# A change to a kernel

A Trainium2 kernel in raw Bass for eight cores. Each change is traced through the code before it is run; then its result is given, and at the end why.

## The inputs

From the reference program:

~~~python
kernel_name = 'mk_decoder_postln_d2_seqx_r8_97d042'
~~~

The reference program's inputs, by name, type and shape, before any split over the cores:

~~~text
x: float32 [32, 100, 256]
ctx_512: float32 [32, 1444, 64]
L0_attn_Wq: float32 [256, 256]
L0_attn_bq: float32 [256]
L0_attn_Wk: float32 [256, 256]
L0_attn_bk: float32 [256]
L0_attn_Wv: float32 [256, 256]
L0_attn_bv: float32 [256]
L0_attn_Wo: float32 [256, 256]
L0_attn_bo: float32 [256]
L0_xattn_Wq: float32 [256, 256]
L0_xattn_Wkv_expand: float32 [512, 64]
L0_xattn_Wout: float32 [256, 256]
L0_ffn_W1: float32 [1024, 256]
L0_ffn_W2: float32 [256, 1024]
L1_attn_w_norm: float32 [256]
L1_attn_w_qkv: float32 [384, 256]
L1_attn_w_out: float32 [256, 256]
L1_xattn_Wq: float32 [2048, 256]
L1_xattn_w_kc_q: float32 [16, 128, 192]
L1_xattn_w_kc_kv: float32 [16, 128, 64]
L1_xattn_W_qr: float32 [16, 192, 64]
L1_xattn_W_kr: float32 [16, 64, 64]
L1_xattn_Wo: float32 [256, 2048]
L1_ffn_w_gate: float32 [1024, 256]
L1_ffn_w_up: float32 [1024, 256]
L1_ffn_w_down: float32 [256, 1024]
~~~

## The kernel

This version passes the check below. Parts that the changes do not touch are left out, as marked.

~~~python
from contextlib import ExitStack
import numpy as np
import concourse.bass as bass
from concourse import mybir
F32 = mybir.dt.float32
F16 = mybir.dt.float16
BF16 = mybir.dt.bfloat16
ALU = mybir.AluOpType
ACT = mybir.ActivationFunctionType
AX = mybir.AxisListType
P = 128
CORES = 8
BY_BATCH = ("x", "ctx_512")
SLOTS = 4
HALF = SLOTS // 2
D = 256
DC = D // P
FF = 1024
FC = FF // P
LAT = 64
# ... lines 21 to 28 left out
EPS = 1e-5
MAGIC = 12582912.0
QMAX, QMIN = 32767.0, -32768.0
ACT_SCALE = 0.1
PART1 = 4 * HD1
NEG = -1.0e30
HPB = 4
VROWS = P // HPB
SUM_ROW = HD0
NPIECE = 3
WSCALE = 64.0
UH = 4
UNITS = HX // UH
PAIRS = NCH // 2
# ... lines 43 to 71 stand in the diff
            taken += 1
LATE = [stage for group in GROUPS[len(GROUPS) - LAG:] for stage in group]
def chunk_keys(c):
    return KP if c < LASTK else KP - 1
def chunk_at(c):
    return c * KP if c < LASTK else LASTK * KP + (c - LASTK) * (KP - 1)
def shape_constants(T):
    ident = np.eye(P, dtype=np.float32)
    causal = np.where(np.tril(np.ones((T, T), bool)), 0.0, NEG).astype(np.float32)
    def heads_of_rows(width):
        return (np.arange(P)[:, None] // width == np.arange(P // width)[None, :]).astype(np.float32)
# ... lines 83 to 102 left out
def decoder_kernel(nc, a):
    B, T, _ = a["x"].shape
# ... lines 105 to 107 left out
    with ExitStack() as ctx:
        def sb(name, shape, dt=F32):
            return ctx.enter_context(nc.sbuf_tensor(name, shape, dt))
        sems = {}
        def sem(name):
            if name not in sems:
                sems[name] = ctx.enter_context(nc.semaphore(name))
            return sems[name]
# ... lines 116 to 119 left out
        ones = sb("ones", [P, P])
# ... lines 121 to 136 left out
        w_a0 = {k: w_a0_all[:, n] for n, k in enumerate(("Wq", "Wk", "Wv", "Wo"))}
# ... lines 138 to 142 left out
        w_f0a = sb("f0_W1", [P, DC, FF])
        w_f0b = sb("f0_W2", [P, FC, D])
        w_norm = sb("w_norm_sb", [T, D])
        NQKV = (H1 + 2 * KV1) * HD1
        w_qkv_i = sb("w_qkv_i", [P, DC, NQKV], BF16)
        w_out_i = sb("w_out_i", [P, DC, D], BF16)
        w_f1g, w_f1d = w_f0a, w_f0b
# ... lines 150 to 154 left out
        def per_pair(name, shape, dt=F32):
            rooms = [sb(f"{name}{n}", [shape[0], HALF, *shape[1:]], dt) for n in range(SLOTS // HALF)]
            return rooms, [rooms[j // HALF][:, j % HALF] for j in range(SLOTS)]
# ... lines 158 to 179 left out
        hid_pair, hid = per_pair("hid", [P, FC, T])
        hid_room = [b[:].rearrange("p f t -> p (f t)") for b in hid]
        w_room = out_w[:].rearrange("p h e -> p (h e)")
        w_qkv, w_out = [w_room[:, at:at + DC * width].rearrange("p (c e) -> p c e", c=DC)
                        for at, width in ((0, NQKV), (DC * NQKV, D))]
        quant = per_slot("quant", [T, D], BF16)
        quantT = per_slot("quantT", [P, DC, T], BF16)
        qkv = [b[0:T, 0:NQKV] for b in hid_room]
        rot = [b[0:T, NQKV:NQKV + (H1 + KV1) * HD1] for b in hid_room]
# ... lines 189 to 195 left out
        normed = attn
# ... lines 197 to 218 left out
        wstat = sb("wstat", [P, 8])
        wtmp = fhid[:].rearrange("p s q -> p (s q)")[:, 0:DC * NQKV].rearrange("p (c e) -> p c e", c=DC)
        room = [prob_ring[:, 2 * i:2 * i + 2, :, :].rearrange("p i s q -> p (i s q)") for i in range(2)]
        used = [0]
        def part(rows, *shape):
            n = int(np.prod(shape))
            at = used[0]
            used[0] += n
            views = [r[0:rows, at:at + n] for r in room]
# ... lines 228 to 239 left out
        psum = ctx.enter_context(nc.psum_tensor("psum", [P, 8, 512], F32))
# ... lines 241 to 244 left out
        front_bank = [psum[:, b, :] for b in (0, 5, 6, 7)]
# ... lines 246 to 254 left out
                    (w_out, a["L1_attn_w_out"].rearrange("(c p) e -> p c e", p=P))]
        x0_loads = [(w_x0kv, a["L0_xattn_Wkv_expand"]),
                    (w_x0q, a["L0_xattn_Wq"].rearrange("(c p) e -> p c e", p=P)),
                    (w_x0o, a["L0_xattn_Wout"].rearrange("(c p) e -> p c e", p=P))]
        f0_loads = [(w_f0a, a["L0_ffn_W1"].rearrange("(c p) e -> p c e", p=P)),
                    (w_f0b, a["L0_ffn_W2"].rearrange("(c p) e -> p c e", p=P))]
        rotary_loads = [(cosx, a["cosx"]), (sinx, a["sinx"]), (cos1, a["cos1"]), (sin1, a["sin1"]),
                        (w_norm, a["L1_attn_w_norm"].to_broadcast([T, D]))]
        gate_up_loads = [(w[:, c, :], a[name].rearrange("(c p) e -> p c e", p=P)[:, c, :])
                         for w, name in ((w_f1g, "L1_ffn_w_gate"), (w_f1u, "L1_ffn_w_up")) for c in range(DC)]
        late_loads = [(w_f1d[:], a["L1_ffn_w_down"].rearrange("(c p) e -> p c e", p=P))]
# ... lines 266 to 272 stand in the diff
                       and (stage in PREP_STAGES or stage[0] == "a1" and stage[2] in ("scores", "turn"))]
        assert len(prep_points) == 3 * HX
        PREPARE = {point: n for n, point in enumerate(prep_points)}
        SPLITS = 2 * DC * 2
        SPLIT_IN = {(("a1", r, "scores"), SLOTS - 1): r for r in range(H1 // HPB)}
        assert len(SPLIT_IN) == SPLITS
        def split_piece(n):
            which, c, half = n // (2 * DC), n // 2 % DC, n % 2
            lo, hi = half * FF // 2, (half + 1) * FF // 2
            return [w_f1s[which][low][:, c, lo:hi] for low in range(2)] + [(w_f1g, w_f1u)[which][:, c, lo:hi]]
        LATE_AFTER = 2
        def half_sem(name, j):
            return sem(f"{name}_{'ab'[j // HALF]}")
        def need(eng, name, j, r=0, R=1):
            eng.wait_ge(sem(name), j * R + r + 1)
# ... lines 288 to 291 left out
        def need_round(eng, name, j, r, R):
            eng.wait_ge(half_sem(name, j), r * HALF + j % HALF + 1)
        FILL = {"x0_pause": 1, "oT1": 1, "ln3": 1, "normed": 2, "quant_x": 3, "quant_xT": 1, "qkv1": 1, "rope": 2, "low1": 3,
                "qT1": 1, "kT1": 1, "kT1_pause": 4, "quant_o": 3, "out_a1": 2}
# ... lines 296 to 300 left out
        def early_bank(n):
            return psum[:, EARLY_BANKS[n % len(EARLY_BANKS)], :]
        NORMS = ("ln1", "ln2", "ln3", "ln4")
        XNORMS = ("ln5", "final")
        def need_nth(eng, name, j, tag, tags):
            if tags is XNORMS:
                eng.wait_ge(sem(name), norm_order.index((tag, j, 0)) + 1)
            else:
                eng.wait_ge(half_sem(name, j), tags.index(tag) * HALF + j % HALF + 1)
        def norm_sem(name, j):
            return sem(name) if name.startswith("xnorm") else half_sem(name, j)
# ... lines 312 to 340 left out
        def unit_items(g):
# ... lines 342 to 361 left out
            if g in ROTATE_STEPS:
                items.append(("rotate", 0, HALF * 4 + ROTATE_STEPS.index(g)))
# ... lines 364 to 367 left out
        def opening():
            late = [[("front", j, stage) for stage in LATE] for j in range(HALF, SLOTS)]
# ... lines 370 to 382 left out
        numbers = {x: n for n, x in enumerate(x for x in ITEMS if x[0] in USES and x[:2] != ("turn", 0))}
        BY_ACT = ("row",)
        act_count = {x: n + 1 for n, x in enumerate(x for x in numbers if x[0] in BY_ACT)}
        dve_count = {x: n + 1 for n, x in enumerate(x for x in numbers if x[0] not in BY_ACT)}
# ... lines 387 to 392 left out
        before, last_in, bank_of, first_use = {}, {}, {}, {}
# ... lines 394 to 396 left out
        before[FIRST_QUERY], first_use[FIRST_QUERY], bank_of[FIRST_QUERY] = [], [], SCORE[:1]
        for at, item in enumerate(ITEMS):
            if item == FIRST_QUERY:
                continue
            if item in numbers and item not in bank_of or item[0] in BEGINS:
                free = [b for b in WORK if b != held and (at > switch or b not in LATE_BANKS)]
# ... lines 403 to 411 left out
        def work_bank(item):
            banks = bank_of[item]
            return psum[:, banks[0]:banks[-1] + 1, :] if len(banks) > 1 else psum[:, banks[0], :]
        @block.sync
        def _(sp):
# ... lines 417 to 435 left out
            load(f0_loads, "f0_weights")
# ... lines 437 to 444 left out
            for h in range(2, HX):
                load_head(h)
                n = h - LATE_AFTER
                if n == 0:
                    for j in (HALF - 1, SLOTS - 1):
                        need(sp, "out_f0", j)
# ... lines 451 to 455 left out
            for j in range(1, SLOTS):
                need_round(sp, "a1_scores", j, H1 // HPB - 1, H1 // HPB)
# ... lines 458 to 473 left out
        def _(pe):
            def mm(out, lhsT, rhs, start=True, stop=True):
                return nc.tensor.matmul(out, lhsT, rhs, start=start, stop=stop)
            pe.wait_ge(sem("constants_set"), 1)
            filler = ones[:].bitcast(BF16)
            def warm(n):
                for _ in range(2 * n):
                    mm(psum[:, ACC, 0:2 * P], filler[:, 0:P], filler)
            warm(WARM)
            pe.wait_ge(sem("x_in"), 48)
            def fill(n):
                for _ in range(2 * n):
                    mm(psum[:, ACC, 0:2 * P], ident_b[:], filler)
            def prepare_head(n):
                h, third = divmod(n, 3)
                i = h % 2
                if third == 0:
                    pe.wait_ge(sem(f"head_weights{i}"), 16 * 3 * (h // 2 + 1))
                    for c in range(2):
                        last = mm(psum[0:QH, 1, c * LAT:(c + 1) * LAT], qrT_h[i][:, c * QH:(c + 1) * QH], krT_h[i])
                    last.then_inc(sem("qrkr"), 1)
                elif third == 1:
                    pe.wait_ge(sem("qrkr_sb"), h + 1)
                    for c in range(2):
                        last = mm(psum[0:KX, 1, 2 * LAT:3 * LAT], kcqT_h[i][:, c, :], qrkr[i][:, c, :], c == 0, c == 1)
                    last.then_inc(sem("cqk"), 1)
                else:
                    if h >= 1:
                        pe.wait_ge(sem("head_stored"), h)
                    if i == 0:
                        pe.wait_ge(sem("head_weights1"), 16 * 3 * (h // 2 + 1))
                        for n in range(2):
                            mm(psum[n * LAT:(n + 1) * LAT, 3, 0:D], kckv_h[n], woT_h[n])
                    pe.wait_ge(sem("cqk_sb"), h + 1)
                    for c in range(DC):
                        last = mm(psum[:, 3, D + c * LAT:D + (c + 1) * LAT], wq_h[i][:, c * P:(c + 1) * P], cqk[i])
# ... lines 510 to 515 left out
            def project(out, lhsT, rhs, chunks):
                for c in range(chunks):
                    last = mm(out, lhsT[:, c, :], rhs[:, c, :], c == 0, c == chunks - 1)
                return last
            def pair_major(out, w, pair, cols):
                for n, m in enumerate(cols):
                    for c in range(DC):
                        last = mm(out[:, n * HALF * T:(n + 1) * HALF * T], w[:, c, m * P:(m + 1) * P], xT_pair[pair][:, :, c, :],
                                  c == 0, c == DC - 1)
                return last
            def split_product(out, w, src):
                terms = [(c, low_w, low_x) for c in range(DC) for low_w, low_x in ((0, 0), (0, 1), (1, 0))]
                for n, (c, low_w, low_x) in enumerate(terms):
                    last = mm(out, w[low_w][c], src[:, c, low_x * T:(low_x + 1) * T], n == 0, n == len(terms) - 1)
                return last
            def attention_round(j, stage):
                tag, r, half = stage
                heads, groups, hd, picks = (H0, H0, HD0, picks0) if tag == "x0" else (H1, KV1, HD1, picks1)
                R = heads // HPB
                bank = front_bank[j]
                if half == "scores":
                    if r == 0:
                        need(pe, *(("x0_qT", j // HALF) if tag == "x0" else ("kT1_sb", j)))
                        need(pe, tag + "_v", j)
                    else:
                        need_round(pe, tag + "_outT", j, r - 1, R)
                    need_round(pe, tag + "_kblock", j, r, R)
                    mm(bank[0:T, 0:HPB * T], ident_b[0:T, 0:T], mask[:], True, False)
                    if tag == "x0":
                        last = mm(bank[0:T, 0:HPB * T], qT[j][:, r // (P // HD0 // HPB), :],
                                  kblock[j][:, r % 2, :, :], False, True)
                    else:
                        last = mm(bank[0:T, 0:HPB * T], qpartsT[j][:, r, :], kblock1[j][:, r % 2, :, :], False, True)
                    last.then_inc(half_sem(tag + "_scores", j), 1)
                elif half == "values":
                    need_round(pe, tag + "_exp", j, r, R)
                    if r > 0:
                        need_round(pe, tag + "_kept", j, r - 1, R)
                    for h in range(HPB):
                        last = mm(bank[h * VROWS:(h + 1) * VROWS, PVC:PVC + T], vaug[j][:, (r * HPB + h) * groups // heads, :],
                                  probsT[j][:, h, :])
                    last.then_inc(half_sem(tag + "_values", j), 1)
                else:
                    if half == "turn":
                        need_round(pe, tag + "_shifted", j, r, R)
# ... lines 561 to 563 left out
                    if r > 0:
                        need_round(pe, tag + "_outT", j, r - 1, R)
                        last = mm(bank[0:T, PVC:PVC + HPB * (hd + 1)], outT[j], picks[:].rearrange("p h d -> p (h d)"))
                    last.then_inc(half_sem(tag + "_turned", j), 1)
            def front(j, stage):
# ... lines 569 to 571 left out
                elif stage == "xT0":
                    mm(bank[0:LAT, DC * T:(DC + 1) * T], ctx_head[:, j, :], ident[0:T, 0:T])
                    flip(bank, xf[j]).then_inc(sem("xT0"), 1)
                elif stage == "qk0":
# ... lines 576 to 579 left out
                    pair_major(bank, w_a0["Wk" if j % HALF else "Wq"], j // HALF, range(DC)).then_inc(sem("qk0"), 1)
                elif stage == "v0":
                    if j % HALF == 0:
                        need(pe, "exp_relu", j)
                        pe.wait_ge(sem("a0_more"), 16 * len(a0_more_loads))
                        pair_major(bank, w_a0["Wv"], j // HALF, range(DC)).then_inc(sem("v0"), 1)
                elif stage == "kv_x0":
                    pe.wait_ge(sem("phi_v"), (j // HALF + 1) * DC)
                    pe.wait_ge(sem("x0_weights"), 16 * len(x0_loads))
                    for m in range(DC):
                        mm(bank[:, m * T:(m + 1) * T], w_x0kv[:, m * P:(m + 1) * P], ctx_headT[j][:])
                    mm(bank[0:T, DC * T:DC * T + D], ctx_headT[j][:], w_x0kv[:, D:2 * D]).then_inc(sem("kv_x0"), 1)
                elif stage == "out_a0":
                    need(pe, "context0", j)
                    need(pe, "x0_v", j)
                    mm(bank[0:T, 0:D], ones[0:1, 0:T], bo[0:1, :], True, False)
                    for c in range(DC):
                        last = mm(bank[0:T, 0:D], kv0[j][:, c, :], w_a0["Wo"][:, c, :], False, c == DC - 1)
# ... lines 598 to 601 left out
                elif stage == "q_x0":
                    if j % HALF == 0:
                        need(pe, "xT1_sb", j | 1)
                        pe.wait_ge(sem("tables"), 16 * len(table_loads))
                        pair_major(bank, w_x0q, j // HALF, range(DC)).then_inc(sem("q_x0"), 1)
                elif stage == "oT1":
                    need_round(pe, "x0_attn", j, H0 // HPB - 1, H0 // HPB)
                    flip(bank, attn[j]).then_inc(sem("oT1"), 1)
                elif stage == "out_x0":
                    need(pe, "oT1_sb", j)
                    project(bank[0:T, 0:D], xT[j], w_x0o, DC).then_inc(sem("out_x0"), 1)
# ... lines 613 to 627 stand in the diff
                elif stage == "quant_xT":
                    need(pe, "quant_x", j)
                    flip(bank.bitcast(BF16), quant[j], BF16).then_inc(sem("quant_xT"), 1)
                elif stage == "qkv1":
                    need(pe, "quant_xT_sb", j)
                    project(bank[0:T, 0:NQKV], quantT[j], w_qkv_i, DC).then_inc(sem("qkv1"), 1)
                elif stage in ("qT1", "kT1"):
                    need(pe, "low1", j)
                    if stage == "kT1":
                        need(pe, "qT1_sb", j)
# ... lines 638 to 648 left out
            def project_heads(out, j, first, end):
                released(pe, ("sums", j * UNITS + end * UNITS // (HX // 2) - 1, 0))
                for h in range(first, end):
                    last = mm(out[0:T, 0:D], ctxn[h // UH][:, h % UH * T:(h % UH + 1) * T], out_w[:, h, :],
                              h == 0, h == HX // 2 - 1)
                return last
            def project_down(out, j, first, end):
                pe.wait_ge(sem("late_weights"), 16 * len(late_loads))
                for c in range(first, end):
                    if c == first or c % HPB == 0:
                        released(pe, ("up", j, c // HPB))
                    last = mm(out[0:T, 0:D], fhid[:, c // HPB, c % HPB * T:(c % HPB + 1) * T], w_f1d[:, c, :],
                              c == 0, c == FC - 1)
                return last
            def turn_keys(out, j, k):
                for c in range(k * CPIECE, (k + 1) * CPIECE):
                    K, at = chunk_keys(c), chunk_at(c) - chunk_at(k * CPIECE)
                    last = nc.tensor.transpose(out[0:LAT, at:at + K], key[j][0:K, c, :], ident[0:K, 0:K])
# ... lines 667 to 678 left out
            def score_chunk(n):
# ... lines 680 to 691 left out
                K, at = chunk_keys(c), chunk_at(c)
                out = psum[0:K, SCORE[n % len(SCORE)], 0:UQ]
                mm(out, keyT_hi[j][:, at:at + K], q_hl[U % 3][:], True, False)
                mm(out, keyT_lo[j][:, at:at + K], q_hm[U % 3][:], False, True).then_inc(sem("chunk_scores"), 1)
            def value_pair(g):
# ... lines 697 to 700 left out
                for s in range(2):
                    c = 2 * p + s
                    K = chunk_keys(c)
                    for half in range(2):
                        last = mm(psum[half * LAT:(half + 1) * LAT, ACC, 0:HU], key[U // UNITS][0:K, c, :],
                                  prob[g % 4][0:K, s, half * HU:(half + 1) * HU], c == 0, c == NCH - 1)
                last.then_inc(sem("pairs_used"), 1)
            def walk(items):
                for item in items:
# ... lines 710 to 755 left out
                    elif what == "max":
# ... lines 757 to 763 left out
                        for s, q in enumerate((q_hl, q_odd)):
                            rows = slice(s * LAT, (s + 1) * LAT)
                            last = mm(out[0:T, s, 0:hi - lo], q[i % 3][rows, heads * T:(heads + 1) * T], keyT_hi[j][rows, lo:hi])
# ... lines 767 to 769 left out
                    elif what == "row":
                        pe.wait_ge(sem("umax"), (i + 1))
                        for h in range(UH):
                            last = mm(out[LAT:LAT + 1, h * T:(h + 1) * T], umax[:, h:h + 1], ident_m[0:T, 0:T])
                        last.then_inc(sem("work_ready"), 1)
                    elif what == "sums":
# ... lines 776 to 782 left out
                        for n, part_of in enumerate(parts):
                            K = KP if n < 2 else chunk_keys(NCH - 1)
                            for half in range(2):
                                last = mm(out[half * LAT:(half + 1) * LAT, 0:HU], ones[0:K, 0:LAT],
                                          part_of[0:K, half * HU:(half + 1) * HU], n == 0, n == len(parts) - 1)
# ... lines 788 to 791 left out
                        need(pe, "ln5", i)
                        flip(out, y[i]).then_inc(sem("work_ready"), 1)
                    elif what in ("gate", "up"):
                        released(pe, ("flip", i, 0))
                        pe.wait_ge(sem("w_split"), SPLITS)
                        for n in range(HPB):
                            m = k * HPB + n
                            last = split_product(out[:, n * T:(n + 1) * T],
                                                 [[w[:, c, m * P:(m + 1) * P] for c in range(DC)] for w in w_f1s[what == "up"]],
                                                 xTf)
                        last.then_inc(sem("work_ready"), 1)
# ... lines 803 to 811 stand in the diff
                    prepare_head(PREPARE[stage, j])
                if (stage, j) in EARLY_KEYS:
                    early_keys(EARLY_KEYS[stage, j])
            walk(ITEMS)
        @block.scalar
        def _(act):
            def run(out, in_, func=ACT.Copy, **kw):
                return nc.scalar.activation(out, in_, func, **kw)
            def measure_weights():
                act.wait_ge(sem("a1_weights"), 16 * len(a1_loads))
                run(wtmp, w_qkv[:], ACT.Abs, accum_out=wstat[:, 0:1]).then_inc(sem("wabs_qkv"), 1)
                act.wait_ge(sem("wabs_qkv"), 1)
                run(wtmp[:, :, 0:D], w_out[:], ACT.Abs, accum_out=wstat[:, 1:2]).then_inc(sem("wabs"), 1)
            def prepare_head(n):
                h, third = divmod(n, 3)
                i = h % 2
                if third == 0:
                    act.wait_ge(sem("qrkr"), h + 1)
                    run(qrkr[i].rearrange("p c d -> p (c d)"), psum[0:QH, 1, 0:2 * LAT]).then_inc(sem("qrkr_sb"), 1)
                elif third == 1:
                    act.wait_ge(sem("cqk"), h + 1)
                    run(cqk[i], psum[:, 1, 2 * LAT:3 * LAT]).then_inc(sem("cqk_sb"), 1)
                else:
# ... lines 835 to 837 left out
                    if i == 0:
                        run(out_w[:, h // 2, :], psum[:, 3, 0:D])
                    run(score_w[:, 0, :, h, :], psum[:, 3, D:D + DC * LAT].rearrange("p (c d) -> p c d", c=DC), scale=WSCALE)\
# ... lines 841 to 843 left out
            def front(j, stage):
                bank = front_bank[j]
                if isinstance(stage, tuple):
                    tag, r, half = stage
                    R, hd = (H0 // HPB, HD0) if tag == "x0" else (H1 // HPB, HD1)
                    if half == "values":
                        need_round(act, tag + "_values", j, r, R)
                        run(outT[j], bank[:, PVC:PVC + T]).then_inc(half_sem(tag + "_outT", j), 1)
                    elif half != "scores":
                        need_round(act, tag + "_turned", j, r, R + 1)
                        if half == "turn":
                            run(probsT[j][:], bank[0:T, 0:HPB * T].rearrange("p (h t) -> p h t", h=HPB), ACT.Exp,
                                scale=hd ** -0.5).then_inc(half_sem(tag + "_exp", j), 1)
                        if r > 1:
                            need_round(act, tag + "_attn", j, r - 2, R)
                        if r > 0:
                            run(out_raw[j][:, 0:HPB * (hd + 1)], bank[0:T, PVC:PVC + HPB * (hd + 1)])\
                                .then_inc(half_sem(tag + "_kept", j), 1)
                elif stage in ("xT0", "xT1", "oT1", "xT2"):
# ... lines 863 to 866 left out
                elif stage == "qk0":
                    need(act, "qk0", j)
                    pair, n = divmod(j, HALF)
                    for c in range(DC):
                        z = bank[:, c * HALF * T:(c + 1) * HALF * T].rearrange("p (s t) -> p s t", s=HALF)
                        run(expq_pair[pair][:, :, n, c, :], z, ACT.Exp, bias=b_a0[:, n, c:c + 1])
                        last = run(reluq_pair[pair][:, :, n, c, :], z, ACT.Relu, bias=b_a0[:, n, c:c + 1])
                    last.then_inc(sem("exp_relu"), 1)
                elif stage == "kv_x0":
                    need(act, "kv_x0", j)
                    act.wait_ge(sem("tables_set"), 1)
                    run(kT0[j][:], two(bank)).then_inc(sem("kT0"), 1)
                    run(vaug[j][:, :, 0:HD0], bank[0:T, DC * T:DC * T + D].rearrange("p (h d) -> p h d", h=H0))\
                        .then_inc(sem("x0_v"), 1)
                elif stage == "q_x0":
                    if j % HALF == 0:
# ... lines 883 to 889 stand in the diff
                            run(hid[i][:], hid[i][:], ACT.Gelu_apprx_tanh).then_inc(sem("gelu"), 1)
                elif stage == "normed":
                    need(act, "ln3", j)
                    run(normed[j][:], xf[j][:], ACT.Square, accum_out=stat[j][:, 10:11]).then_inc(sem("squares"), 1)
                elif stage in ("quant_xT", "quant_oT"):
                    need(act, stage, j)
                    run(quantT[j][:], two(bank.bitcast(BF16))).then_inc(sem(stage + "_sb"), 1)
                elif stage == "rope":
                    need(act, "rotated", j)
                    q = rot[j][:, 0:H1 * HD1].rearrange("t (h d) -> t h d", d=HD1)
# ... lines 900 to 904 left out
                elif stage == "qT1":
                    need(act, "qT1", j)
# ... lines 907 to 924 left out
            def exp_chunk(n):
# ... lines 926 to 930 left out
                K = chunk_keys(n % NCH)
                run(prob[g % 4][0:K, s, :], psum[0:K, SCORE[n % len(SCORE)], 0:UQ], ACT.Exp).then_inc(sem("chunk_exp"), 1)
            def walk(items):
                for item in items:
# ... lines 935 to 939 left out
                    elif what == "context":
# ... lines 941 to 944 left out
                        run(ctxn[u // 2][:, u % 2 * HU:(u % 2 + 1) * HU], psum[:, ACC, 0:HU]).then_inc(sem("context_copied"), 1)
# ... lines 946 to 970 left out
            for stage, j in front_order():
                if (stage, j) == (ROUND_AT, 0):
# ... lines 973 to 977 left out
                    early_keys(EARLY_KEYS[stage, j])
                if (stage, j) in SPLIT_IN:
                    split_high(SPLIT_IN[stage, j])
            walk(ITEMS)
        @block.vector
        def _(dve):
            V = nc.vector
            dve.wait_ge(sem("x_in"), 48)
            dve.wait_ge(sem("tables"), 16 * len(table_loads))
            V.tensor_copy(ident_b[:], ident[:])
            V.tensor_copy(ident_h[:], ident[:])
            V.tensor_scalar(ident_m[:], ident[:], -1.0, None, ALU.mult)
# ... lines 990 to 997 stand in the diff
                V.tensor_scalar(wstat[:, 6:8], wstat[:, 2:4], 1.0 / 127.0, None, ALU.mult).then_inc(sem("wscale"), 1)
                dve.wait_ge(sem("wscale"), 3)
                dve.wait_ge(sem("wabs"), 1)
                for n, (w, wi, width) in enumerate(((w_qkv, w_qkv_i, NQKV), (w_out, w_out_i, D))):
                    t = wtmp[:, :, 0:width]
                    V.tensor_scalar(t, w[:], wstat[:, 4 + n:5 + n], MAGIC, ALU.mult, ALU.add).then_inc(sem("wround"), 1)
                    dve.wait_ge(sem("wround"), 3 * n + 1)
                    V.tensor_scalar(t, t, MAGIC, -1.0, ALU.subtract, ALU.max).then_inc(sem("wround"), 1)
                    dve.wait_ge(sem("wround"), 3 * n + 2)
                    V.tensor_scalar(wi[:], t, 1.0, None, ALU.min).then_inc(sem("wround"), 1)
                    dve.wait_ge(sem("wround"), 3 * n + 3)
# ... lines 1009 to 1012 left out
            def normalise(j, tag, tags, name, out, t, st):
                need_nth(dve, name + "_rstd", j, tag, tags)
                V.tensor_scalar(out[:], t[:], st[:, 6:7], st[:, 9:10], ALU.subtract, ALU.mult).then_inc(sem(tag), 1)
            def residual(j, ready, tag):
                need(dve, ready, j)
                V.tensor_tensor(xf[j][:], front_bank[j][0:T, 0:D], xf[j][:], ALU.add).then_inc(sem("vector_step"), 1)
                after_step(dve, "vector_step")
                variance(j, tag, NORMS, "norm", xf[j], stat[j])
            def attention_round(j, stage):
                tag, r, half = stage
                heads, hd = (H0, HD0) if tag == "x0" else (H1, HD1)
                R = heads // HPB
                bank = front_bank[j]
                raw = bank[0:T, 0:HPB * T].rearrange("p (h t) -> p h t", h=HPB)
                if half == "scores":
                    need_round(dve, tag + "_scores", j, r, R)
                    V.tensor_reduce(rowmax[j][:], raw, AX.X, ALU.max).then_inc(sem("vector_step"), 1)
                    after_step(dve, "vector_step")
                    V.tensor_tensor(scores[j][:], raw, rowmax[j][:].unsqueeze(2).broadcast_to([T, HPB, T]),
                                    ALU.subtract).then_inc(half_sem(tag + "_shifted", j), 1)
                elif half != "turn" and r > 0:
                    need_round(dve, tag + "_kept", j, r - 1, R)
# ... lines 1035 to 1038 left out
                    at = (r - 1) * HPB * hd
                    V.tensor_tensor(attn[j][:, at:at + HPB * hd].rearrange("p (h d) -> p h d", h=HPB),
                                    sums[:, :, 0:hd], rs.unsqueeze(2).broadcast_to([T, HPB, hd]), ALU.mult)\
                        .then_inc(half_sem(tag + "_attn", j), 1)
            def quantise(pair, src, col, tag):
# ... lines 1044 to 1048 left out
                V.tensor_scalar(both[:, :, 3:4], both[:, :, 0:1], EPS, None, ALU.max).then_inc(sem("vector_step"), 1)
                after_step(dve, "vector_step")
                V.reciprocal(both[:, :, 4:5], both[:, :, 3:4]).then_inc(sem("vector_step"), 1)
                V.tensor_scalar(both[:, :, 11:12], both[:, :, 3:4], wstat[0:T, col:col + 1], None, ALU.mult)
                after_step(dve, "vector_step")
                V.tensor_scalar(both[:, :, 5:6], both[:, :, 4:5], 127.0, None, ALU.mult).then_inc(sem("vector_step"), 1)
                after_step(dve, "vector_step")
                for j in pair:
                    rounded = V.tensor_scalar(src[j][:], src[j][:], stat[j][:, 5:6], MAGIC, ALU.mult, ALU.add)
                rounded.then_inc(sem("vector_step"), 1)
                after_step(dve, "vector_step")
                for j in pair:
                    V.tensor_scalar(quant[j][:], src[j][:], MAGIC, 127.0, ALU.subtract, ALU.min).then_inc(sem(tag), 1)
            def front(j, stage):
# ... lines 1063 to 1065 left out
                elif stage == "qk0":
                    need(dve, "exp_relu", j)
                    pair, n = divmod(j, HALF)
                    both = reluq_pair[pair][:, :, n]
                    V.scalar_tensor_tensor(out=both, in0=expq_pair[pair][:, :, n], scalar=1.0, in1=both,
                                           op0=ALU.min, op1=ALU.add).then_inc(sem("phi"), 1)
                elif stage == "v0":
                    pair = j // HALF
                    if j % HALF == 0:
                        need(dve, "v0", pair)
                        need(dve, "phi", j | 1)
                        for c in range(DC):
                            V.scalar_tensor_tensor(out=kv0_pair[pair][:, :, c, :], scalar=b_a0[:, 2, c:c + 1],
                                                   in0=bank[:, c * HALF * T:(c + 1) * HALF * T].rearrange("p (s t) -> p s t", s=HALF),
                                                   in1=reluq_pair[pair][:, :, 1, c, :],
                                                   op0=ALU.add, op1=ALU.mult).then_inc(sem("phi_v"), 1)
                        dve.wait_ge(sem("phi_v"), (pair + 1) * DC)
                    for c in range(DC):
                        last = V.tensor_tensor_scan(expq[j][:, 0, c, :], ones[:, 0:T], kv0[j][:, c, :], 0.0,
                                                    ALU.mult, ALU.add)
                    last.then_inc(sem("vector_step"), 1)
                    after_step(dve, "vector_step")
                    V.scalar_tensor_tensor(out=kv0[j][:], in0=reluq[j][:, 0, :, :], scalar=HD0 ** -0.5,
                                           in1=expq[j][:, 0, :, :], op0=ALU.mult, op1=ALU.mult)\
                        .then_inc(sem("context0"), 1)
                elif stage == "out_a0":
                    residual(j, "out_a0", "ln1")
                elif stage == "out_x0":
                    residual(j, "out_x0", "ln2")
                elif stage == "out_f0":
# ... lines 1096 to 1110 stand in the diff
                            after_step(dve, "vector_step")
                            V.tensor_scalar(hid[i][:], hid[i][:], MAGIC, ACT_SCALE, ALU.subtract, ALU.mult)\
                                .then_inc(sem("grid"), 1)
                elif stage == "quant_x":
                    need(dve, "rms", j)
                    dve.wait_ge(sem("rotary"), 16 * len(rotary_loads))
                    scaled = V.scalar_tensor_tensor(out=normed[j][:], in0=xf[j][:], scalar=stat[j][:, 13:14],
                                                    in1=w_norm[:], op0=ALU.mult, op1=ALU.mult)
                    if j % HALF == HALF - 1:
                        scaled.then_inc(sem("vector_step"), 1)
                        after_step(dve, "vector_step")
                        quantise((j - 1, j), normed, 6, "quant_x")
                elif stage == "qkv1":
                    need(dve, "qkv1", j)
                    V.tensor_scalar(qkv[j][:], bank[0:T, 0:NQKV], stat[j][:, 11:12], None, ALU.mult)\
                        .then_inc(sem("qkv1_sb"), 1)
                elif stage == "rope":
                    need(dve, "rot_sin", j)
                    n = (H1 + KV1) * HD1
                    V.tensor_tensor(qkv[j][:, 0:n], qkv[j][:, 0:n], cos1[:], ALU.mult).then_inc(sem("vector_step"), 1)
                    after_step(dve, "vector_step")
                    V.tensor_tensor(rot[j][:], rot[j][:], qkv[j][:, 0:n], ALU.add).then_inc(sem("rotated"), 1)
# ... lines 1133 to 1143 left out
                elif stage == "quant_o":
                    if j % HALF == HALF - 1:
                        need_round(dve, "a1_attn", j, H1 // HPB - 1, H1 // HPB)
                        quantise((j - 1, j), attn, 7, "quant_o")
                elif stage == "out_a1":
                    need(dve, "out_a1", j)
                    V.scalar_tensor_tensor(out=xf[j][:], in0=bank[0:T, 0:D], scalar=stat[j][:, 11:12],
                                           in1=xf[j][:], op0=ALU.mult, op1=ALU.add).then_inc(sem("vector_step"), 1)
                    after_step(dve, "vector_step")
                    variance(j, "ln4", NORMS, "norm", xf[j], stat[j])
            def prepare_head(n):
                h, third = divmod(n, 3)
                if third == 2:
                    dve.wait_ge(sem("head_high"), h + 1)
                    V.scalar_tensor_tensor(out=score_w[:, 1, :, h, :], scalar=WSCALE, in1=score_w[:, 0, :, h, :],
                                           in0=psum[:, 3, D:D + DC * LAT].rearrange("p (c d) -> p c d", c=DC),
                                           op0=ALU.mult, op1=ALU.subtract).then_inc(sem("head_stored"), 1)
# ... lines 1161 to 1170 left out
            def walk(items):
                for item in items:
# ... lines 1173 to 1181 left out
                    elif what == "gate":
                        need(dve, "tanh", i, k, 2)
                        V.scalar_tensor_tensor(out=fhid[:, k, :], in0=fhid[:, k, :], scalar=1.0, in1=w[:, 0:HPB * T],
                                               op0=ALU.add, op1=ALU.mult).then_inc(sem("dve_read"), 1)
                    elif what == "up":
                        released(dve, ("gate", i, k))
                        V.scalar_tensor_tensor(out=fhid[:, k, :], in0=w[:, 0:HPB * T], scalar=0.5 / WSCALE ** 2, in1=fhid[:, k, :],
                                               op0=ALU.mult, op1=ALU.mult)\
# ... lines 1190 to 1199 left out
                    elif what == "down":
                        V.tensor_tensor(y[i][:], w[0:T, 0:D], y[i][:], ALU.add).then_inc(sem("dve_read"), 1)
# ... lines 1202 to 1204 left out
                    elif what == "query":
                        dve.wait_ge(sem("q_high"), (i + 1))
                        for part, high, at in ((w[0:LAT, 0:HU], q_hl[i % 3][0:LAT, 0:HU], 0),
                                               (w[LAT:P, 0:HU], q_odd[i % 3][LAT:P, :], HU)):
                            low = V.scalar_tensor_tensor(out=q_hl[i % 3][LAT:P, at:at + HU], in0=part, scalar=1.0 / WSCALE,
                                                         in1=high, op0=ALU.mult, op1=ALU.subtract)
# ... lines 1211 to 1221 left out
                    elif what == "sums":
# ... lines 1223 to 1227 left out
                        V.tensor_tensor(c, c, w[:, 0:HU], ALU.mult).then_inc(sem("dve_read"), 1)
                    elif what == "out":
                        V.tensor_tensor(x[i][:], w[0:T, 0:D], x[i][:], ALU.add).then_inc(sem("dve_read"), 1)
                        released(dve, item)
                    elif what == "ln5":
                        variance(i, "ln5", XNORMS, "xnorm", x[i], xstat[i])
                    elif what == "final":
                        variance(i, "final", XNORMS, "xnorm", y[i], xstat[i])
                    elif what == "ln5_end" and i == SLOTS - 1:
                        normalise(i, "ln5", XNORMS, "xnorm", y[i], x[i], xstat[i])
                    elif what == "final_end" and i == SLOTS - 1:
# ... lines 1239 to 1245 stand in the diff
                if (stage, j) == ("quant_o", HALF - 1):
                    prepare_head(3 * HX - 1)
# ... lines 1248 to 1254 stand in the diff
        def _(pool):
            G = nc.gpsimd
            G.memset(ones[:], 1.0)
            G.memset(mhalf[:], -0.5)
            G.memset(eps[:], EPS)
            G.memset(minus[:], -1.0)
            G.memset(scale[:], WSCALE)
            G.memset(per_d[:], 1.0 / D).then_inc(sem("constants_set"), 1)
            for j in range(SLOTS):
                G.memset(vaug[j][:], 1.0)
# ... lines 1265 to 1268 left out
            def root(j, tag, tags, name, st):
                need_nth(pool, name + "_var", j, tag, tags)
                G.tensor_tensor(st[:, 8:9], st[:, 7:8], eps[0:T, :], ALU.add).then_inc(sem("pool_step"), 1)
# ... lines 1272 to 1277 left out
                G.tensor_tensor(st[:, 10:11], st[:, 6:7], st[:, 9:10], ALU.mult).then_inc(sem("pool_step"), 1)
                after_step(pool, "pool_step")
                G.tensor_tensor(st[:, 11:12], st[:, 10:11], minus[0:T, :], ALU.mult).then_inc(norm_sem(name + "_rstd", j), 1)
            def block_keys(j, tag, r):
                heads, rows, blocks, keysT = (H0, rows0, kblock, kT0) if tag == "x0" else (H1, rows1, kblock1, kpartsT)
                per = rows.shape[1] // HPB
                if r >= 2:
                    need_round(pool, tag + "_scores", j, r - 2, heads // HPB)
                at = r % per * HPB
                G.tensor_tensor(blocks[j][:, r % 2, :, :],
                                keysT[j][:, r // per:r // per + 1, :].broadcast_to([P, HPB, T]),
                                rows[:, at:at + HPB].unsqueeze(2).broadcast_to([P, HPB, T]), ALU.mult)\
                    .then_inc(half_sem(tag + "_kblock", j), 1)
            def front(j, stage):
                if isinstance(stage, tuple):
                    tag, r, half = stage
                    if half == "scores" and r + 1 < (H0 if tag == "x0" else H1) // HPB:
# ... lines 1295 to 1298 left out
                elif stage in ("out_a0", "out_x0", "out_f0", "out_a1"):
                    tag = {"out_a0": "ln1", "out_x0": "ln2", "out_f0": "ln3", "out_a1": "ln4"}[stage]
                    root(j, tag, NORMS, "norm", stat[j])
                elif stage == "normed":
                    need(pool, "squares", j)
                    G.tensor_tensor(stat[j][:, 12:13], stat[j][:, 10:11], per_d[0:T, :], ALU.mult)\
                        .then_inc(sem("pool_step"), 1)
                    after_step(pool, "pool_step")
                    G.tensor_tensor(stat[j][:, 14:15], stat[j][:, 12:13], eps[0:T, :], ALU.add)\
# ... lines 1308 to 1311 left out
                elif stage == "qkv1":
# ... lines 1313 to 1317 left out
                    half = HD1 // 2
                    G.tensor_tensor(r3[:, :, 0:half], q3[:, :, half:HD1], s3[:, :, 0:half], ALU.mult)
                    G.tensor_tensor(r3[:, :, half:HD1], q3[:, :, 0:half], s3[:, :, half:HD1], ALU.mult)\
# ... lines 1321 to 1326 left out
            def split_low(n):
# ... lines 1328 to 1330 left out
                G.tensor_tensor(w, w, scale[:].broadcast_to([P, FF // 2]), ALU.mult).then_inc(sem("pool_step"), 1)
                after_step(pool, "pool_step")
                G.tensor_tensor(low, w, high, ALU.subtract).then_inc(sem("w_split"), 1)
            def rotate_keys(j, n):
                half = LAT // 2
                sx = sinx[:].rearrange("p (c d) -> p c d", c=NCH)
                if n == 0:
# ... lines 1338 to 1341 left out
                    G.tensor_tensor(keyrot[:, :, 0:half], ctx_tok[j][:, :, half:LAT], sx[:, :, 0:half], ALU.mult)
                elif n == 1:
                    G.tensor_tensor(keyrot[:, :, half:LAT], ctx_tok[j][:, :, 0:half], sx[:, :, half:LAT], ALU.mult)\
                        .then_inc(sem("pool_step"), 1)
                    after_step(pool, "pool_step")
                elif n == 2:
                    G.tensor_tensor(ctx_tok[j][:], ctx_tok[j][:], cosx[:].rearrange("p (c d) -> p c d", c=NCH),
                                    ALU.mult).then_inc(sem("pool_step"), 1)
                    after_step(pool, "pool_step")
                else:
                    G.tensor_tensor(key[j][:], ctx_tok[j][:], keyrot[:], ALU.add).then_inc(sem("keys_rotated"), 1)
            def add_probabilities(g):
# ... lines 1354 to 1359 left out
                K = chunk_keys(2 * p)
                old = prob[(g - 1) % 4] if p == 1 else psums
                G.tensor_tensor(psums[0:K, :, :], old[0:K, :, :], prob[g % 4][0:K, :, :], ALU.add)\
                    .then_inc(sem("prob_sum"), 1)
                if p == PAIRS - 1:
# ... lines 1365 to 1367 left out
                    G.tensor_tensor(ptotal[0:KP, :], psums[0:KP, 0, :], psums[0:KP, 1, :], ALU.add)\
# ... lines 1369 to 1381 left out
            for stage, slot in front_order():
                front(slot, stage)
                if slot == HALF - 1 and stage in ROTATE_AT:
# ... lines 1385 to 1392 left out
    T = v["x"].shape[1]
# ... lines 1394 to 1424 left out
~~~

## The check

Each version is built for the chip and then run in the instruction-level simulator with its race detector on. The run must end, and the outputs must be finite and agree with the reference within bounds. A version can fail by a data race, a semaphore race, a deadlock, NaN or inf, wrong values, a read of memory that it has not written, or a refusal by the build. The simulator fills memory that was never written with NaN and refuses most reads of bytes that still belong to an earlier tile.

## Change 1, to the kernel above

~~~diff
--- before.py
+++ after.py
@@ -43,29 +43,20 @@
 CPIECE = NCH // NPIECE
 FRONT = (["xT0", "qk0", "v0", "kv_x0", "out_a0", "ln1", "xT1", "q_x0"]
          + [("x0", r, half) for r in range(H0 // HPB) for half in ("scores", "turn", "values")] + ["x0_pause", ("x0", H0 // HPB, "last")]
-         + ["oT1", "out_x0", "ln2", "xT2", "hid_a", "hid_pause", "hid_b", "out_f0", "ln3", "normed", "quant_x",
+         + ["oT1", "out_x0", "ln2", "xT2", "hid_a", "hid_pause", "out_f0", "ln3", "normed", "quant_x",
             "quant_xT", "qkv1", "rope", "low1", "qT1", "kT1", "kT1_pause"]
          + [("a1", r, half) for r in range(H1 // HPB) for half in ("scores", "turn", "values")] + ["a1_pause", ("a1", H1 // HPB, "last")]
          + ["quant_o", "quant_oT", "out_a1"])
 LAG = 1
-LONG_LAG = 3
-GROW = "hid_a"
-SHRINK = "quant_xT"
 STARTS = [t for t, stage in enumerate(FRONT) if not isinstance(stage, tuple) or stage[2] == "turn" or stage[1:] == (0, "scores")]
 GROUPS = [FRONT[lo:hi] for lo, hi in zip(STARTS, STARTS[1:] + [len(FRONT)])]
-def group_of(stage):
-    return next(g for g, group in enumerate(GROUPS) if stage in group)
-def lag_of(g):
-    grown = max(0, g - group_of(GROW) + 1)
-    shrunk = max(0, g - group_of(SHRINK) + 1)
-    return max(LAG, min(LONG_LAG, LAG + grown) - shrunk)
 def front_order():
     taken = 0
     for g in range(len(GROUPS)):
         for stage in GROUPS[g]:
             for j in range(HALF):
                 yield stage, j
-        while taken < g + 1 - lag_of(g):
+        while taken < g + 1 - LAG:
             for stage in GROUPS[taken]:
                 for j in range(HALF, SLOTS):
                     yield stage, j
@@ -266,7 +257,8 @@
         ROTATE_AT = [FRONT[FRONT.index(first) + n] for first in (("x0", H0 // HPB - 1, "turn"), ("a1", 0, "turn"))
                      for n in range(4)]
         ROTATE_STEPS = range(6, 30, 3)
-        ROUND_AT = "hid_b"
+        ROUND_AT = "hid_a"
+        HID_BANKS = ((0, 2), (5, 4), (6, 1), (7, 3))
         PREP_STAGES = ("normed", "quant_x", "quant_xT", "qkv1", "rope", "low1", "qT1", "kT1")
         PREP_SLOTS = (1, 3)
         prep_points = [(stage, j) for stage, j in front_order() if j in PREP_SLOTS
@@ -613,15 +605,12 @@
                 elif stage == "xT2":
                     need(pe, "ln2", j)
                     flip(bank, xf[j]).then_inc(sem("xT2"), 1)
-                elif stage in ("hid_a", "hid_b"):
-                    second = stage == "hid_b"
-                    if second:
-                        need_round(pe, "rounded", j, 0, 2)
-                    else:
-                        need(pe, "xT2_sb", j | 1)
-                        pe.wait_ge(sem("f0_weights"), 16 * len(f0_loads))
-                    at = second * HPB + j % HALF * (HPB // HALF)
-                    pair_major(bank, w_f0a, j // HALF, range(at, at + HPB // HALF)).then_inc(half_sem("hid0", j), 1)
+                elif stage == "hid_a":
+                    need(pe, "xT2_sb", j | 1)
+                    pe.wait_ge(sem("f0_weights"), 16 * len(f0_loads))
+                    for n, b in enumerate(HID_BANKS[j]):
+                        at = (j % HALF * 2 + n) * (FC // 4)
+                        pair_major(psum[:, b, :], w_f0a, j // HALF, range(at, at + FC // 4)).then_inc(half_sem("hid0", j), 1)
                 elif stage == "out_f0":
                     need(pe, "gelu", j)
                     project(bank[0:T, 0:D], hid[j], w_f0b, FC).then_inc(sem("out_f0"), 1)
@@ -803,9 +792,9 @@
                     elif what == "down":
                         project_down(out, i, EARLY_DOWN if i == SLOTS - 2 else 0, FC).then_inc(sem("work_ready"), 1)
             for stage, j in front_order():
-                if (stage, j) == (ROUND_AT, 0):
+                if (stage, j) == ("hid_pause", 0):
                     pe.wait_ge(sem("wabs"), 1)
-                    mm(psum[:, 3, 0:2], ones[:], wstat[:, 0:2]).then_inc(sem("wabs_sum"), 1)
+                    mm(psum[:, 4, 500:502], ones[:], wstat[:, 0:2]).then_inc(sem("wabs_sum"), 1)
                 front(j, stage)
                 fill(FILL.get(stage, 0))
                 if (stage, j) in PREPARE:
@@ -883,7 +872,7 @@
                         need(act, "q_x0", j // HALF)
                         run(qT_pair[j // HALF][:].rearrange("p s c t -> p c s t"),
                             bank[:, 0:DC * HALF * T].rearrange("p (c s t) -> p c s t", c=DC, s=HALF)).then_inc(sem("x0_qT"), 1)
-                elif stage == "hid_b":
+                elif stage == "hid_pause":
                     if j % 2 == 1:
                         for i in (j - 1, j):
                             need(act, "grid", i)
@@ -990,8 +979,8 @@
             V.tensor_copy(mask[:], causal[:].unsqueeze(1).broadcast_to([T, HPB, T])).then_inc(sem("tables_made"), 1)
             def round_weights():
                 dve.wait_ge(sem("wabs_sum"), 1)
-                V.tensor_scalar(wstat[:, 2:3], psum[:, 3, 0:1], 1.0 / (D * NQKV), EPS, ALU.mult, ALU.max)
-                V.tensor_scalar(wstat[:, 3:4], psum[:, 3, 1:2], 1.0 / (D * D), EPS, ALU.mult, ALU.max)\
+                V.tensor_scalar(wstat[:, 2:3], psum[:, 4, 500:501], 1.0 / (D * NQKV), EPS, ALU.mult, ALU.max)
+                V.tensor_scalar(wstat[:, 3:4], psum[:, 4, 501:502], 1.0 / (D * D), EPS, ALU.mult, ALU.max)\
                     .then_inc(sem("wscale"), 1)
                 dve.wait_ge(sem("wscale"), 1)
                 V.reciprocal(wstat[:, 4:6], wstat[:, 2:4]).then_inc(sem("wscale"), 1)
@@ -1096,15 +1085,15 @@
                     residual(j, "out_f0", "ln3")
                 elif stage in ("ln1", "ln2", "ln3"):
                     normalise(j, stage, NORMS, "norm", xf[j], xf[j], stat[j])
-                elif stage in ("hid_a", "hid_b"):
-                    half = int(stage == "hid_b")
-                    at = half * HPB + j % HALF * (HPB // HALF)
-                    h = hid_pair[j // HALF][:, :, at:at + HPB // HALF, :].rearrange("p s m t -> p m s t")
-                    need_round(dve, "hid0", j, half, 2)
-                    V.tensor_scalar(h, bank[:, 0:HPB * T].rearrange("p (m s t) -> p m s t", m=HPB // HALF, s=HALF),
-                                    1.0 / ACT_SCALE, MAGIC, ALU.mult, ALU.add).then_inc(half_sem("rounded", j), 1)
-                    if half and j % HALF == HALF - 1:
-                        need_round(dve, "rounded", j, 1, 2)
+                elif stage == "hid_a":
+                    for n, b in enumerate(HID_BANKS[j]):
+                        at = (j % HALF * 2 + n) * (FC // 4)
+                        h = hid_pair[j // HALF][:, :, at:at + FC // 4, :].rearrange("p s m t -> p m s t")
+                        dve.wait_ge(half_sem("hid0", j), j % HALF * 2 + n + 1)
+                        V.tensor_scalar(h, psum[:, b, 0:HPB * T].rearrange("p (m s t) -> p m s t", m=FC // 4, s=HALF),
+                                        1.0 / ACT_SCALE, MAGIC, ALU.mult, ALU.add).then_inc(half_sem("rounded", j), 1)
+                    if j % HALF == HALF - 1:
+                        dve.wait_ge(half_sem("rounded", j), 4)
                         for i in (j - 1, j):
                             V.tensor_scalar(hid[i][:], hid[i][:], MAGIC + QMAX, MAGIC + QMIN, ALU.min, ALU.max)\
                                 .then_inc(sem("vector_step"), 1)
@@ -1239,7 +1228,7 @@
                         normalise(i, "final", XNORMS, "xnorm", y[i], y[i], xstat[i])
             for stage, j in front_order():
                 front(j, stage)
-                if (stage, j) == (ROUND_AT, HALF - 1):
+                if (stage, j) == (ROUND_AT, SLOTS - 1):
                     round_weights()
                 if PREPARE.get((stage, j), 0) > 0:
                     prepare_head(PREPARE[stage, j] - 1)
@@ -1248,7 +1237,7 @@
                 if (stage, j) in EARLY_KEYS:
                     k = EARLY_KEYS[stage, j]
                     lower_keys(0, k, early_bank(k)).then_inc(sem("early_low"), 1)
-                if (stage, j) == ("hid_a", SLOTS - 1):
+                if (stage, j) == ("qT1", SLOTS - 1):
                     ones_row(0)
             walk(ITEMS)
         @block.gpsimd
~~~

### Trace

1. Hunks in order.
 - Stage list: `hid_b` goes; `LONG_LAG`, `GROW`, `SHRINK` and `lag_of` go; late slots 2,3 run one group behind throughout.
 - Constants: `ROUND_AT` becomes `hid_a`; `HID_BANKS` is ((0,2),(5,4),(6,1),(7,3)).
 - PE `hid_a`: two banks per slot, `hid0` raised twice per slot, the wait on `rounded` removed.
 - PE loop: the weight-sum matmul moves to `("hid_pause", 0)` and to `psum[:, 4, 500:502]`.
 - ACT: the gelu moves to `hid_pause`.
 - DVE: `round_weights` reads bank 4, columns 500 and 501; `hid_a` reads two banks per slot; `round_weights` runs after `("hid_a", 3)`; `ones_row(0)` moves to `("qT1", 3)`.

2. Shapes. FC = 8, so FC // 4 = 2. The values of `at` are 0, 2 for an even slot and 4, 6 for an odd one, so each pair covers chunks 0 to 7 once. Each `pair_major` writes 2·2·T = 4T columns, and DVE reads `0:HPB * T` = 4T. Is 500:502 outside that? In "turn" the bank holds the 4T scores and, from PVC, another region live at the same time; "values" writes `PVC:PVC + T`. The value of PVC is not printed; if it lies after the 4T columns, 5T ≤ 512, so 4T is at most 408. The columns are then disjoint. The bank is shared all the same.

3. Order with lag 1. The sequence is: `hid_a`(0,1); `xT2`(2,3); `hid_pause`(0,1); `hid_a`(2,3); `out_f0`(0,1); `hid_pause`(2,3); `ln3`(0,1); `out_f0`(2,3); `normed`(0,1).

4. Semaphores of `hid_a`. PE raises `hid0_a` to 1, 2 (slot 0) and 3, 4 (slot 1). DVE waits for `j % HALF * 2 + n + 1` = 1, 2, 3, 4. `rounded_a` reaches 4 and DVE waits for 4. The b pair repeats this with its own semaphores. Each count has one producing engine, so no other increment can meet a wait.

5. Can it hang? DVE `round_weights` stands after `hid_a`(3) and needs `wabs_sum`, raised by PE at `hid_pause`(0), which precedes PE's `hid_a`(2). PE there needs `wabs` from ACT; the ACT lines after `if (stage, j) == (ROUND_AT, 0):` are left out, but that point lies before ACT's `hid_pause` gelu. ACT's gelu for 0 and 1 needs `grid` 1 and 2, raised by DVE in `hid_a`(1), which depends only on PE `hid_a`(0,1). PE `out_f0`(0) needs `gelu` 1. No cycle appears in the printed lines.

6. Removed wait. The old second half waited for `rounded` before rewriting the same bank. The new code writes different banks, so that reuse is gone. `out_f0`(j) writes banks 0, 5, 6, 7 after `need(pe, "gelu", j)`; gelu follows `grid`, which follows all four reads of the pair. That closes it for the front banks.

7. Banks 1 and 3 hold slots 2 and 3. Their next printed writer is PE `prepare_head`, first at `("normed", 1)`. PE has by then passed `out_f0`(2,3), which needs `gelu` 3 and 4 and so DVE's reads of banks 6, 1, 7, 3. Ordered. Any earlier occupants of those two banks through early keys would be in left-out lines.

8. Fills into ACC. Head preparation keeps live data in banks 1 and 3 while fills run, and the front owns 0, 5, 6, 7, so ACC is most plausibly 2 or 4; its definition is left out. The next fill after `hid_a` is at `ln3`(0), after `out_f0`(0,1) has waited for gelu 2. Slots 0 and 1 have then been read from banks 2 and 4, so hidden activations survive. Were ACC bank 4, that fill would also be unordered with DVE's read of 500:502 in `round_weights`; this stays conditional.

9. Bank 4 at `hid_pause`(0). The accesses are:
 - PE writes bank 4 columns 0:4T in `hid_a`(1), n = 1.
 - DVE reads them: `V.tensor_scalar(h, psum[:, b, 0:HPB * T]...` with b = 4, after `hid0_a` = 4.
 - PE then runs `xT2`(2,3) and `mm(psum[:, 4, 500:502], ones[:], wstat[:, 0:2])`.

 Does anything make PE wait for that DVE read? The printed wait at the matmul is `pe.wait_ge(sem("wabs"), 1)`, raised by ACT's `measure_weights`, which waits for `a1_weights` and its own first pass, not for DVE rounding. PE's `xT2`(2) waits for `ln2` 3 and `xT2`(3) for 4; DVE issues those in `ln2`(2,3), before its `hid_a`(0,1). So they say nothing about the read. The `rounded` wait is removed, and `gelu` is first awaited by PE at `out_f0`(0), after this matmul. ACT's `need(act, "grid", i)` comes at `hid_pause`(1), later than ACT's `ROUND_AT` point, so a measurement called there gives no indirect edge either.

10. Does a disjoint column range help? The Trainium skill's PSUM page says that two engines on one bank and 32-partition quadrant collide even at disjoint columns, a TensorE write against a VectorE read included, and that the chip does not stall. The matmul with `ones[:]` ([P, P]) writes all 128 partitions; the DVE read covers all 128. Every quadrant is shared.

11. Is overlap realistic? DVE starts reading bank 4 when PE finishes `hid_a`(1). PE then has only two flips before the sum, and ACT can have finished `wabs` during the long fp32 products. The two lie close in time, and no semaphore separates them. The old placement used bank 3, which the old hidden stages did not use, so this hazard is new.

12. Remaining places. `round_weights` reads bank 4 after `wabs_sum`, which covers its own operand. It precedes `quantise` for quant_x(0,1) in DVE order and itself waits for `wscale` 3, so `wstat[:, 6:8]` is ready. `prep_points` names no removed stage. The body of `ones_row` and the early-key points are left out.

13. Weighing. Indices, counts, gelu order and bank reuse close. The open fault is PE's write of bank 4 at `hid_pause`(0), unordered with DVE's read of slot 1's second hidden bank. It is met before anything else found. The forecast is a data race by PSUM bank conflict; the doubt is whether the detector compares banks or only bytes, since the columns are probably disjoint.

Verdict before the run: it fails with a data race (chance of passing: 33 in 100).

### Result

The version failed with a data race.

~~~text
PsumBankConflict: PSUM bank conflict (core 0): DVE READ(psum) and the earlier PE WRITE(psum) both use PSUM bank 4, partitions 0-31, and nothing orders them: the earlier instruction is PE instruction #347 and engine DVE is only synchronized with PE instructions through #342.
Prior Instruction I-734 :  PE Matmult wait:S[wabs]>=1 out=[dt.float32@psum_set+2548:[[4096, 128], [1, 2]]] in=[dt.float32@wstat_set:[[8, 128], [1, 2]], dt.float32@ones_set:[[128, 128], [1, 128]]] start_tensor_calc=True stop_tensor_calc=True tile_size=(128, 128) tile_position=(0, 0)  update:S[wabs_sum]++1
Current Instruction I-6201 : DVE TensorScalarPtr wait:S[hid0_a]>=4 out=[dt.float32@hid0_set+600:[[1600, 128], [100, 2], [800, 2], [1, 100]]] in=[dt.float32@psum_set+2048:[[4096, 128], [1, 400]], 10, 12582912] op0=AluOpType.mult reverse0=False op1=AluOpType.add reverse1=False apply_transpose=False is_tensor_scalar_addr=False is_scalar_tensor_tensor=False is_tensor_tensor_scan=False negate_second_output=False  update:S[rounded_a]++1
~~~

## Trying a fix

Step 9 found this fault. PE #347 (I-734), the `wabs_sum` matmul into bank 4, waits only for `wabs`; DVE I-6201 reads that bank after `hid0_a` 4, synchronized only through #342. A wait for `rounded_a` 4 is needed there. Step 8's conditional later bank-4 write likewise needs `wscale` 1.

~~~diff
--- before.py
+++ after.py
@@ -794,6 +794,9 @@
             for stage, j in front_order():
                 if (stage, j) == ("hid_pause", 0):
+                    pe.wait_ge(half_sem("rounded", HALF - 1), 2 * HALF)
                     pe.wait_ge(sem("wabs"), 1)
                     mm(psum[:, 4, 500:502], ones[:], wstat[:, 0:2]).then_inc(sem("wabs_sum"), 1)
+                if (stage, j) == ("out_f0", 0):
+                    pe.wait_ge(sem("wscale"), 1)
                 front(j, stage)
                 fill(FILL.get(stage, 0))
~~~

The fourth `rounded_a` increment comes from the read in the message, so the matmul now follows it. DVE needs only PE's `hid_a`(0,1) to get there. `wscale` 1 comes after `hid_a`(3) and `wabs_sum`, both before PE's `out_f0`(0), so neither wait closes a cycle; the later increments are DVE's own, in order. The remaining risk is an earlier user of banks 1 to 4, or `ones_row`, in left-out lines. Chance of passing: 77 in 100.

The patched version passed the check.

The run confirms that the wait for `rounded_a` orders the weight sum after the DVE read; the patched version was not run on a chip. That wait cures the fault and keeps the two-bank stage. The `wscale` wait rests on the left-out definition of `ACC`, was not tested alone, and may be more order than needed: `out_f0`(0) on PE can no longer start before DVE has read the sums. No further place shows in the printed lines.

## Why change 1 failed

The rule that decides the case is a PSUM bank shared by two engines on the same partitions without an order between them; disjoint columns do not lift it. Before the change the sum went to bank 3, which no hidden stage used.

A chip is exposed too: the Trainium skill's PSUM page reports error 1004 for overlapping TensorE and VectorE accesses in one bank and quadrant. The change was not run on a chip, so no actual overlap has been shown there.

The trace in hindsight. Step 9 decided it, and it holds. The instruction numbers fit step 11: the two `xT2` flips, at two transposes each, plus the sum make five. With T = 100, 4T is 400, within step 2's bound of 408.

Step 13's doubt is settled: the checker compares banks, since the columns are disjoint.

Steps 2 and 8 rested on the unprinted PVC and ACC; steps 5, 7 and 12 touched left-out lines. Step 8's conditional race on columns 500:502 was never reported, and the patched version orders that read before `out_f0`(0), so the runs do not tell whether ACC is bank 4.

To carry over. When a change gives a stage more PSUM banks or moves a small matmul into a spare corner of a bank, list every other engine's reads and writes of that bank in the same quadrants, earlier and later, and find the wait that orders each against the new access. On trn2 disjoint columns in one bank and quadrant do not help.
